# A change to a kernel

A Trainium2 kernel in raw Bass. Each change is traced through the code before it is run; then its result is given, and at the end why.

## The inputs

From the reference program:

~~~python
kernel_name = 'mk_prb_d2_jaxref_r4_c7d531'
~~~

The reference program's inputs, by name, type and shape:

~~~text
L0_attn_hidden_states: float32 [4, 1024, 256]
L0_attn_alpha: float32 [1, 1, 256]
L0_attn_fc_w: float32 [256, 256]
L0_attn_fc_b: float32 [256]
L0_attn_fc_r_w: float32 [256, 256]
L0_attn_fc_r_b: float32 [256]
L0_attn_fc_i_w: float32 [256, 256]
L0_attn_fc_i_b: float32 [256]
L0_attn_fc_gate_w: float32 [256, 256]
L0_attn_fc_gate_b: float32 [256]
L0_attn_norm_w: float32 [256]
L0_attn_norm2_w: float32 [256]
L0_attn_mlp_gate_w: float32 [768, 256]
L0_attn_mlp_gate_b: float32 [768]
L0_attn_mlp_fc_w: float32 [768, 256]
L0_attn_mlp_fc_b: float32 [768]
L0_attn_out_w: float32 [256, 768]
L0_attn_out_b: float32 [256]
L0_ffn_fast_b: float32 [16, 16]
L0_ffn_w_fc: float32 [1024, 256]
L0_ffn_w_proj: float32 [256, 1024]
L0_ffn_u: float32 [1024, 16]
L0_ffn_v: float32 [16, 256]
L0_ffn_gate: float32 []
L1_attn_norm_w: float32 [256]
L1_attn_skip_w: float32 [512, 256]
L1_attn_in_w: float32 [512, 256]
L1_attn_conv_w: float32 [512, 4]
L1_attn_conv_b: float32 [512]
L1_attn_wd1: float32 [64, 512]
L1_attn_wd2: float32 [512, 64]
L1_attn_wd2_b: float32 [512]
L1_attn_wB: float32 [16, 512]
L1_attn_wC: float32 [16, 512]
L1_attn_A_log: float32 [512, 16]
L1_attn_W_D: float32 [512]
L1_attn_out_w: float32 [256, 512]
L1_ffn_gate_w: float32 [256, 8]
L1_ffn_gate_b: float32 [8]
L1_ffn_w1: float32 [8, 256, 2048]
L1_ffn_b1: float32 [8, 2048]
L1_ffn_w2: float32 [8, 1024, 256]
L1_ffn_b2: float32 [8, 256]
~~~

## The kernel

This version passes the check below. Parts that the changes do not touch are left out, as marked.

~~~python
import math
from contextlib import ExitStack
import concourse.bass as bass
from concourse import mybir
P = 128
F32 = mybir.dt.float32
F32R = mybir.dt.float32r
BF16 = mybir.dt.bfloat16
I32 = mybir.dt.int32
U32 = mybir.dt.uint32
ALU = mybir.AluOpType
ACT = mybir.ActivationFunctionType
AX_X = mybir.AxisListType.X
NTOK = 4096
# ... lines 15 to 20 left out
SUB = T // P
# ... lines 22 to 43 left out
TOPK = 2
FF = 1024
KF = FF // P
NJ = NTOK // P
NPICK = TOPK * NJ
S = 256
NT = (NTOK * TOPK + NE * (S - 1)) // S
# ... lines 51 to 56 left out
def layer0(nc, dram):
    for name, shape in (("rec", (NSLOT, REC)), ("ext", (P, NJ, EXT))):
# ... lines 59 to 66 left out
    with ExitStack() as ctx:
# ... lines 68 to 90 left out
        neghalf = sb("neghalf", [P, SUB])
        eps_ln, eps_rms0, eps_rms1 = (sb(f"eps_{n}", [P, SUB]) for n in ("ln", "rms0", "rms1"))
# ... lines 93 to 95 left out
        xt = sb("xt", [P, SUB, D])
        xres = sb("xres", [P, SUB, D])
        xn = sb("xn", [P, SUB, D])
        hn = sb("hn", [P, SUB, D])
        x1 = sb("x1", [P, SUB, D])
        xn1 = sb("xn1", [P, SUB, D])
        xr1 = sb("xr1", [P, SUB, D])
        x1p = sb("x1p", [P, SUB, D])
        stats = sb("stats", [P, SUB, 6])
        mv = sb("mv", [P, SUB, 2])
        stats1 = sb("stats1", [P, SUB, 6])
        seen = sb("seen", [P, SUB])
        mv1 = sb("mv1", [P, SUB, 2])
        small = sb("small", [P, 6, SUB])
        small1 = sb("small1", [P, 6, SUB])
        lg = sb("lg", [P, NCH * SUB, 8])
# ... lines 112 to 220 left out
        def _(pool):
# ... lines 222 to 249 left out
            with pool.Fori(0, NCH) as c:
# ... lines 251 to 256 left out
                pool.tensor_tensor(xres[:], xres[:], brow[:].rearrange("p (o d) -> p o d", o=1).to_broadcast([P, SUB, D]),
# ... lines 258 to 322 left out
        def _(dve):
            dve.memset(eps0[:], EPS_RMS0).then_inc(s_prep, 1)
            def statistics(src, st, mvt, done, base):
                for s in range(SUB):
                    dve.bn_stats(st[:, s], src[:, s]).then_inc(done, 1)
                dve.wait_ge(done, base + SUB)
                dve.tensor_copy(seen[:], st[:, :, 0]).then_inc(done, 1)
                for s in range(SUB):
                    dve.bn_aggr(mvt[:, s], st[:, s]).then_inc(done, 1)
            def centre(src, mvt, sm, done, normed, rms_normed, parts=range(SUB)):
# ... lines 333 to 420 left out
            with dve.Fori(0, NCH) as c:
# ... lines 422 to 456 left out
                for m in range(KM):
# ... lines 458 to 462 left out
                    if m == KM - SUB:
                        dve.wait_ge(s_st, c * 9 + 18)
                        dve.wait_ge(s_pw, c * 7 + 14)
                    if m >= KM - SUB:
                        centre(xt, mv, small, s_ln, xn, hn, [m - (KM - SUB)])
# ... lines 468 to 484 left out
                for s in range(SUB):
# ... lines 486 to 491 left out
                inc_drained(dve.tensor_tensor(lg[:, bass.ds(c * SUB, SUB), :], ps("L")[:, 0:SUB * 8].rearrange("p (s e) -> p s e", e=8),
                                              gb[:].rearrange("p (o e) -> p o e", o=1).to_broadcast([P, SUB, 8]),
                                              ALU.add), "L")
        @block.tensor
        def _(pe):
# ... lines 497 to 519 left out
            first = order.index("XT0")
            after = order.index("N0")
            for b in range(BANKS):
                skipped = sum(1 for p in range(first) if p % BANKS == b)
# ... lines 524 to 537 left out
            def turn(g, src, k, c):
                wait_bank(pe, g, c)
                for s in range(SUB):
# ... lines 541 to 563 left out
            with pe.Fori(0, NCH) as c:
# ... lines 565 to 578 left out
                    product(f"F{m}", (w_fh, w_fl), slice(m * P, (m + 1) * P), (xnTh, xnTl), KD, c,
                            ready=x_ready if m == 0 else None)
                for m in range(KM):
                    for j, name in enumerate(("MG", "MF")):
                        product(f"{name}{m}", (w_mh, w_ml), slice(j * MLP + m * P, j * MLP + (m + 1) * P), (h2h, h2l), KD, c,
                                ready=h2_ready if m + j == 0 else None)
                pe.wait_ge(s_hs2, c * KD + KD)
                for j in range(2):
                    wait_bank(pe, f"O{j}", c)
                    for s in (2 * j, 2 * j + 1):
                        cols = slice(s * P, (s + 1) * P)
                        out = ps(f"O{j}")[:, (s % 2) * D:(s % 2 + 1) * D]
                        for k in range(KD):
                            mm(out[:, k * P:(k + 1) * P], hs2[:, k, cols], ident[:], start=(s % 2 + k == 0), stop=False,
                               skip_group_check=True)
                        for m in range(KH):
                            if s == 0:
                                pe.wait_ge(s_fsq, c * KH + (m + 1))
                            mm(out, fT[:, m, cols], w_j[:, m], start=False, stop=False, skip_group_check=True)
                        for m in range(KM):
                            if s == 0:
                                wait_drained(pe, f"MF{m}", c)
                            last = mm(out, mT[:, m, cols], w_o[:, m], start=False, stop=(s % 2 == 1 and m == KM - 1),
                                      skip_group_check=True)
                    inc_filled(last, f"O{j}")
                project(c)
                pe.wait_ge(s_l1, c * 12 + 8)
                for k in range(KD):
                    turn(f"N{k}", xn1, k, c)
                for k in range(KD):
                    turn(f"Q{k}", xr1, k, c)
                wait_bank(pe, "L", c)
                for s in range(SUB):
                    for k in range(KD):
                        if s == 0:
                            wait_drained(pe, f"N{k}", c)
                        last = mm(ps("L")[:, s * 8:(s + 1) * 8], xn1T[:, k, s * P:(s + 1) * P], gw[:, k],
                                  start=(k == 0), stop=(k == KD - 1))
                inc_filled(last, "L")
LOWZ_STEP = 1 + 2 * KD + 3 + 1
PREP_STEPS = LOWZ_STEP + 2 * (2 + 4 * KD) + 2 + 4 * KH + 2 * KD
E_IN = 512
KE = E_IN // P
NST = 16
DR = 64
TAPS = 4
PAD = TAPS - 1
NSEQ = NTOK // SEQ
V1 = {}
_at = 0
for _name, _n in (("norm_w", KD), ("conv_w", KE * TAPS), ("conv_b", KE), ("dt_b", KE), ("A_log", KE * NST),
                  ("W_D", KE)):
    V1[_name] = _at
    _at += _n
NV1 = _at
def mamba(nc, dram):
    HALF = KE // 2
    NB = 5
    NA = 4
    NG = 4
    NU = 2 * NST
# ... lines 640 to 645 stand in the diff
        p = q - 1 if g[0] == "O" else q + 2 if g[:2] == "IN" else q + 1
        return p if 0 <= p < NCH else None
    slots = [(-2, n) for n in range(24, NU)] + [(q, n) for q in range(-1, NCH) for n in range(NU)]
    order = [(ahead[n], chunk_of(ahead[n], q)) for q, n in slots if n in ahead and chunk_of(ahead[n], q) is not None]
    order += [("O0", NCH - 1), ("O1", NCH - 1)]
    turn = {key: k for k, key in enumerate(order)}
    bT = nc.dram_tensor("scratch_bT", (NCH, NST, T), F32, kind="Internal").ap()
    with ExitStack() as ctx:
        def sb(name, shape, dt=F32):
            return ctx.enter_context(nc.sbuf_tensor("m_" + name, shape, dt))
        def sem(name):
            return ctx.enter_context(nc.semaphore("m_" + name))
        y = ctx.enter_context(nc.psum_tensor("m_y", [P, HALF, T], F32))
        da = [ctx.enter_context(nc.psum_tensor(f"m_da{i}", [P, T], F32)) for i in range(NA)]
        cb = ctx.enter_context(nc.psum_tensor("m_cb", [P, T], F32))
        rb = ctx.enter_context(nc.psum_tensor("m_rb", [P, T], F32))
        w_si = sb("w_si", [P, KD, 2 * E_IN])
        w_x = sb("w_x", [P, KE, DR + 2 * NST])
        w_dt = sb("w_dt", [DR, E_IN])
        w_out = sb("w_out", [P, KE, D])
        vec = sb("vec", [P, NV1])
        A = sb("A", [P, KE * NST])
        ident = sb("ident", [P, P])
        sel = sb("sel", [3 * 2 * NST, NST], BF16)
        xr = sb("xr", [P, KD, T])
        xpad = sb("xpad", [P, KE, PAD + 2 * T])
        spare = sb("spare", [P, 4, KE, T])
        cv, ez, w, lw = spare[:, 1], spare[:, 1], spare[:, 2], spare[:, 3]
        y1 = [[spare[:, 0, 0:HALF], spare[:, 0, HALF:KE]], [sb("y1", [P, HALF, T])[:]] * 2]
        bcr = spare[DR:DR + 2 * NST, 1, KE - 1]
        pk = spare[:, 2:4]
        xs = [sb(f"xs{h}", [P, KE, T]) for h in range(2)]
        sk = [sb(f"sk{h}", [P, KE, T]) for h in range(2)]
        dl = [sb(f"dl{h}", [P, KE, T]) for h in range(2)]
        ux = [sb(f"ux{h}", [P, KE, T]) for h in range(2)]
        drb = sb("drb", [DR + 2 * NST, T])
        dr = drb[0:DR]
        brow = drb[DR:DR + 2 * NST]
        bc3 = [sb(f"bc3{h}", [3 * 2 * NST, T], BF16) for h in range(2)]
        bc2 = spare[DR:DR + 2 * NST, 1, KE - 2].bitcast(BF16)[:, 0:T]
        diag = sb("diag", [P, KE, P])
        bb = sb("bb", [P, 2, NG, T])
        work = sb("work", [P, NB + 4, HALF, T])
        bx, hc = work[:, 0:NB], work[:, NB:NB + 4]
        rows = sb("rows", [P, 2, REC])
        hh = sb("hh", [P, 2, HALF, T])
        mo = sb("mo", [P, 2, D])
        dst = sb("dst", [P, NPICK], I32)
        carry = sb("carry", [P, NST, KE])
        plan = hc.rearrange("p a b t -> p (a b t)")
        used = [0]
        def part(shape, dt=F32):
            n = math.prod(shape[1:])
            at = used[0]
            used[0] += n
            assert used[0] <= plan.shape[1]
            flat = plan[0:shape[0], at:at + n]
            if dt is not F32:
                flat = flat.bitcast(dt)
            names = "abc"[:len(shape) - 1]
            return flat.rearrange(f"p ({' '.join(names)}) -> p {' '.join(names)}", **dict(zip(names, shape[1:])))
        lg, m8, i8 = part([P, NJ, NE]), part([P, NJ, 8]), part([P, NJ, 8], U32)
        pick, oh, wts, ex = part([P, TOPK, NJ]), part([P, NPICK, NE]), part([P, TOPK, NJ]), part([P, 3, NJ])
        upper, ones, io_e, io_m, io_t = part([P, P]), part([P, P]), part([P, NE]), part([P, TMAX]), part([1, NT])
        tot, incl, cmp = part([P, NE, NPICK]), part([P, NE, NPICK]), part([P, NE, TMAX])
        nt, tend, base, dstf = part([P, NE]), part([P, NE]), part([P, NE]), part([P, NPICK])
        before, cmpt, texf, tex = part([P, NPICK, NE]), part([1, NT, NE]), part([1, NT]), part([1, NT], I32)
        ext = part([P, NJ, EXT])
        onesrow = ones[:, 0:NPICK]
        ps_before, ps_total = y[:, 0], y[:, 1]
        vec_in, w_si_in = sem("vec_in"), sem("w_si_in")
        lg_in, s_c0, s_d, s_ex, s_mm, s_out = sem("lg_in"), sem("c0"), sem("d"), sem("ex"), sem("mm"), sem("plan_out")
        w_in, xr_in, mo_out, b_out = sem("w_in"), sem("xr_in"), sem("mo_out"), sem("b_out")
        b_in = [sem(f"b_in{i}") for i in range(2)]
        rows_in, picks_out = [sem(f"rows_in{i}") for i in range(2)], [sem(f"picks_out{i}") for i in range(2)]
        s_id, s_sel, s_pad, s_prep, s_A = sem("s_id"), sem("s_sel"), sem("s_pad"), sem("s_prep"), sem("s_A")
        filled, drained = sem("filled"), sem("drained")
        s_xp, s_pk, s_sum, s_cv, s_silu = sem("s_xp"), sem("s_pk"), sem("s_sum"), sem("s_cv"), sem("s_silu")
        s_row, s_ez, s_ln, s_wm, s_c, s_lw, s_dl, s_ux = (sem("s_row"), sem("s_ez"), sem("s_ln"), sem("s_wm"), sem("s_c"),
                                                         sem("s_lw"), sem("s_dl"), sem("s_ux"))
        s_exp, s_bx, s_cb, s_scan, s_carry, s_hc, s_y = (sem("s_exp"), sem("s_bx"), sem("s_cb"), sem("s_scan"), sem("s_carry"),
                                                         sem("s_hc"), sem("s_y"))
        s_y1, s_diag, s_hi, s_res, s_mid, s_low = (sem("s_y1"), sem("s_diag"), sem("s_hi"), sem("s_res"), sem("s_mid"),
                                                   sem("s_low"))
        block = ctx.enter_context(nc.Block())
        def wait_filled(eng, g, p):
            eng.wait_ge(filled, turn[g, p] + 1)
        def wait_drained(eng, g, p):
            eng.wait_ge(drained, turn[g, p] + 1)
        def conv_w(e, k):
            at = V1["conv_w"] + e * TAPS + k
            return vec[:, at:at + 1]
        def column(name, e):
            return vec[:, V1[name] + e:V1[name] + e + 1]
        def region(p, e):
            at = PAD + (p % 2) * T
            return xpad[:, e, at:at + T]
        w_loads = [(w_x[:, :, 0:DR], dram["w_x"][:, :, 2 * NST:2 * NST + DR]),
                   (w_x[:, :, DR:DR + 2 * NST], dram["w_x"][:, :, 0:2 * NST]), (w_dt[:], dram["w_dt"]),
                   (w_out[:], dram["w_out"])]
        @block.sync
        def _(sp):
            sp.dma_start(lg, dram["logits"]).then_inc(lg_in, 16)
            sp.dma_start(vec[:], dram["vec1"]).then_inc(vec_in, 16)
            sp.dma_start(w_si[:], dram["w_si"]).then_inc(w_si_in, 16)
            sp.dma_start(xr[:], dram["xrT"][0:P]).then_inc(xr_in, 16)
            for tile, src in w_loads:
                sp.dma_start(tile, src).then_inc(w_in, 16)
            def load_rows(j):
                if j >= NJ:
                    return
                if j >= 2:
                    sp.wait_ge(picks_out[j % 2], 16 * TOPK * (j // 2))
                sp.dma_start(rows[:, j % 2, 0:D], dram["xn1"][j * P:(j + 1) * P, :]).then_inc(rows_in[j % 2], 16)
                sp.dma_start(rows[:, j % 2, D:REC], dram["ext"][:, j, :]).then_inc(rows_in[j % 2], 16)
            def load_xr(p):
                wait_filled(sp, "SK3", p - 1)
                sp.dma_start(xr[:], dram["xrT"][p * P:(p + 1) * P]).then_inc(xr_in, 16)
            def store_b(p):
                sp.wait_ge(s_row, p + 1)
                sp.dma_start(bT[p], brow[0:NST]).then_inc(b_out, 16)
            def load_b(G):
                p, j = G // 8, G % 4
                if p >= NCH:
                    return
                if G % 8 == 0:
                    sp.wait_ge(b_out, 16 * (p + 1))
                if G >= 2:
                    sp.wait_ge(s_bx, (G - 1) * NG)
                src = bT[p:p + 1, j * NG:(j + 1) * NG, :].to_broadcast([P, NG, T])
                sp.dma_start(bb[:, G % 2], src).then_inc(b_in[G % 2], 16)
            def store_rows(p, j):
# ... lines 778 to 797 stand in the diff
                if q > 0:
# ... lines 799 to 813 stand in the diff
        @block.gpsimd
        def _(pool):
            identity(pool, ident, s_id)
            pool.memset(sel[:], 0.0).then_inc(s_sel, 1)
            for k in range(3):
                pool.wait_ge(s_sel, k + 1)
                pool.affine_select(out=sel[:], in_=sel[:], compare_op=ALU.not_equal, fill=1.0, base=-(2 * NST * k + NST),
                                   pattern=[[-1, NST]], channel_multiplier=1).then_inc(s_sel, 1)
            pool.memset(xpad[:, :, 0:PAD], 0.0).then_inc(s_pad, 1)
            pool.memset(ones, 1.0).then_inc(s_c0, 1)
            pool.wait_ge(s_c0, 1)
            pool.affine_select(out=upper, in_=ones, compare_op=ALU.is_gt, fill=0.0, base=0, pattern=[[1, P]],
                               channel_multiplier=-1).then_inc(s_c0, 1)
            pool.iota(io_e, pattern=[[1, NE]], base=0, channel_multiplier=0,
                      allow_small_or_imprecise_dtypes=True).then_inc(s_c0, 1)
            pool.iota(io_m, pattern=[[S, TMAX]], base=0, channel_multiplier=0,
                      allow_small_or_imprecise_dtypes=True).then_inc(s_c0, 1)
            pool.iota(ext[:, :, 0].bitcast(I32), pattern=[[P, NJ]], base=T, channel_multiplier=1).then_inc(s_c0, 1)
            pool.iota(io_t, pattern=[[1, NT]], base=0, channel_multiplier=0,
                      allow_small_or_imprecise_dtypes=True).then_inc(s_c0, 1)
            def conv(p, e):
                taps = pk[:, e % 2]
                pool.wait_ge(s_pk, (p * KE + e + 1) * TAPS)
                pool.tensor_tensor(taps[:, 0:2], taps[:, 0:2], taps[:, 2:4], ALU.add).then_inc(s_sum, 1)
                pool.wait_ge(s_sum, p * KE + e + 1)
                pool.tensor_tensor(cv[:, e], taps[:, 0], taps[:, 1], ALU.add).then_inc(s_cv, 1)
            def alone(q, n):
# ... lines 841 to 847 stand in the diff
            def times_x(p, j):
                cols = slice(HALF * j, HALF * (j + 1))
                pool.wait_ge(s_dl, 2 * p + j + 1)
                pool.wait_ge(s_silu, 2 * p + 1)
                pool.tensor_tensor(ux[p % 2][:, cols], dl[p % 2][:, cols], xs[p % 2][:, cols], ALU.mult).then_inc(s_ux, 1)
            def extra(q, n):
                p = q + 1
                if n == 2 and q >= 1:
                    times_x(q, 1)
                if p >= NCH or p < 0:
                    return
                if n in (1, 4, 7, 10):
                    conv(p, n // 3)
                if n == 17:
                    pool.wait_ge(s_row, p + 1)
                    pool.wait_ge(s_hi, p + 1)
                    alone(q, n)
                    pool.tensor_tensor(bcr, brow, bc3[p % 2][DR:DR + 2 * NST], ALU.subtract).then_inc(s_res, 1)
                    pool.wait_ge(s_res, p + 1)
                if n == 21:
                    pool.wait_ge(s_mid, 2 * p + 2)
                    alone(q, n)
                    pool.tensor_tensor(bc3[p % 2][0:2 * NST], bcr, bc2, ALU.subtract).then_inc(s_low, 1)
                    pool.wait_ge(s_low, p + 1)
                if p == 0:
                    return
                if n in (24, 29):
                    j = (n - 24) // 5
                    cols = slice(HALF * j, HALF * (j + 1))
                    pool.wait_ge(s_wm, 4 * p + 2 * j + 2)
                    pool.tensor_tensor(w[:, cols], ez[:, cols], w[:, cols], ALU.subtract).then_inc(s_c, 1)
                if n in (26, 30):
                    j = (n - 26) // 4
                    cols = slice(HALF * j, HALF * (j + 1))
                    pool.wait_ge(s_c, 2 * p + j + 1)
                    pool.wait_ge(s_ln, p + 1)
                    pool.tensor_tensor(lw[:, cols], lw[:, cols], w[:, cols], ALU.add).then_inc(s_lw, 1)
                if n in (27, 31):
                    j = (n - 27) // 4
                    cols = slice(HALF * j, HALF * (j + 1))
                    pool.wait_ge(s_lw, 2 * p + j + 1)
                    pool.tensor_tensor(dl[p % 2][:, cols], lw[:, cols], dl[p % 2][:, cols], ALU.add).then_inc(s_dl, 1)
                if n == 28:
                    times_x(p, 0)
            def inputs(u):
                q, n = u // NU, u % NU
                if n % NST == 0:
                    pool.wait_ge(s_ux, 2 * q + n // NST + 1)
                if n % NG == 0:
                    G = u // NG
                    pool.wait_ge(b_in[G % 2], 16 * (G // 2 + 1))
                if u >= NB:
                    pool.wait_ge(s_scan, (u - NB + 1) * HALF)
                cols = slice(HALF * (n // NST), HALF * (n // NST + 1))
                slot = bb[:, (u // NG) % 2, n % NG:n % NG + 1]
                pool.tensor_tensor(bx[:, u % NB], ux[q % 2][:, cols], slot.to_broadcast([P, HALF, T]), ALU.mult).then_inc(s_bx, 1)
            for n in range(NU):
                extra(-1, n)
            def spread_rows(a):
                j, k = a // TOPK, a % TOPK
                if k == 0:
                    pool.wait_ge(rows_in[j % 2], 32 * (j // 2 + 1))
                at = k * NJ + j
# ... lines 911 to 923 stand in the diff
        @block.scalar
        def _(act):
            act.wait_ge(vec_in, 16)
            act.activation(A[:], vec[:, V1["A_log"]:V1["A_log"] + KE * NST], ACT.Exp).then_inc(s_prep, 1)
            act.wait_ge(s_id, 2)
            for e in range(KE):
                act.activation(diag[:, e], ident[:], ACT.Copy, scale=column("W_D", e)).then_inc(s_diag, 1)
            def take_in(p, e):
                wait_filled(act, f"IN{e}", p)
                act.activation(region(p, e), rb[:], ACT.Copy).then_inc(drained, 1)
            def taps(p, e, half):
                wait_drained(act, f"IN{e}", p)
                if p >= 1:
                    act.wait_ge(s_dl, 2 * p)
                if p * KE + e >= 2:
                    act.wait_ge(s_cv, p * KE + e - 1)
                at = (p % 2) * T
                for k in (0, 1) if half == 0 else (2,):
                    act.activation(pk[:, e % 2, k], xpad[:, e, at + k:at + k + T], ACT.Copy, scale=conv_w(e, k)).then_inc(s_pk, 1)
                if half == 1:
                    act.activation(pk[:, e % 2, PAD], region(p, e), ACT.Identity, scale=conv_w(e, PAD),
                                   bias=column("conv_b", e)).then_inc(s_pk, 1)
            def take_skip(p, e):
                wait_filled(act, f"SK{e}", p)
                if p >= 2:
                    act.wait_ge(s_y1, 2 * (p - 1))
                act.activation(sk[p % 2][:, e], rb[:], ACT.Copy).then_inc(drained, 1)
            def silu(p):
                act.wait_ge(s_cv, (p + 1) * KE)
                wait_drained(act, "SK3", p)
                act.activation(xs[p % 2][:], cv, ACT.Silu).then_inc(s_silu, 1)
                act.activation(sk[p % 2][:], sk[p % 2][:], ACT.Silu).then_inc(s_silu, 1)
            def take_rows(p):
                wait_filled(act, "BD", p)
                if p >= 1:
                    act.wait_ge(b_out, 16 * p)
                    act.wait_ge(s_low, p)
                if p >= 2:
                    act.wait_ge(s_cb, (p - 1) * NU)
                act.activation(brow, rb[DR:DR + 2 * NST], ACT.Copy).then_inc(s_row, 1)
                act.activation(bc3[p % 2][DR:DR + 2 * NST, :], rb[DR:DR + 2 * NST], ACT.Copy).then_inc(s_hi, 1)
                act.activation(dr, rb[0:DR], ACT.Copy).then_inc(drained, 1)
            def take_rest(p):
                act.wait_ge(s_res, p + 1)
                act.activation(bc2, bcr, ACT.Copy).then_inc(s_mid, 1)
                act.wait_ge(s_mid, 2 * p + 1)
                act.activation(bc3[p % 2][2 * NST:4 * NST, :], bc2, ACT.Copy).then_inc(s_mid, 1)
            def take_step(p, e):
                wait_filled(act, f"DT{e}", p)
                if e == HALF:
                    act.wait_ge(s_low, p + 1)
                if p >= 2:
                    act.wait_ge(s_exp, (p - 1) * NU * HALF)
                act.activation(dl[p % 2][:, e], rb[:], ACT.Relu, bias=column("dt_b", e))
                act.activation(ez[:, e], rb[:], ACT.Abs, bias=column("dt_b", e)).then_inc(drained, 1)
            def take_out(p, j):
                wait_filled(act, f"O{j}", p)
                if 2 * p + j >= 1:
                    act.wait_ge(mo_out, 16 * (2 * p + j))
                act.activation(mo[:], rb[:].rearrange("p (s d) -> p s d", s=2), ACT.Copy).then_inc(drained, 1)
# ... lines 984 to 989 left out
                    if n == 0:
                        take_in(p, 3)
                    if n < 12 and n % 3 < 2:
                        taps(p, n // 3, n % 3)
                    if n in (2, 4, 6, 8):
                        take_skip(p, (n - 2) // 2)
                if q > 0 and n in (10, 12):
                    take_out(q - 1, (n - 10) // 2)
                if 0 <= p < NCH:
                    if n == 12:
                        silu(p)
                    if n == 16:
                        take_rows(p)
                    if n == 18:
                        take_rest(p)
                    if n in (18, 20, 22, 24):
                        take_step(p, (n - 18) // 2)
                    if n in (21, 25):
                        half = (n - 21) // 4
                        wait_drained(act, f"DT{2 * half + 1}", p)
                        both = ez[:, HALF * half:HALF * (half + 1)]
                        act.activation(both, both, ACT.Exp, scale=-1.0).then_inc(s_ez, 1)
                    if n == 25:
                        act.wait_ge(s_ez, 2 * p + 2)
                        act.activation(lw, ez, ACT.Ln, bias=1.0).then_inc(s_ln, 1)
                    if n in (22, 26):
                        half = (n - 22) // 4
                        both = slice(HALF * half, HALF * (half + 1))
                        act.wait_ge(s_ez, 2 * p + half + 1)
                        act.activation(w[:, both], ez[:, both], ACT.Identity, bias=1.0).then_inc(s_wm, 1)
                    if n in (23, 27):
                        half = (n - 23) // 4
                        both = slice(HALF * half, HALF * (half + 1))
                        act.wait_ge(s_wm, 4 * p + 2 * half + 1)
                        act.activation(w[:, both], w[:, both], ACT.Identity, bias=-1.0).then_inc(s_wm, 1)
            def decay(u, i):
                q, n = u // NU, u % NU
                if n % NST == 0 and i == 0:
                    act.wait_ge(s_dl, 2 * q + n // NST + 1)
                    act.wait_ge(s_A, 1)
                d = u * HALF + i
                if d >= NA:
                    act.wait_ge(s_scan, d - NA + 1)
                e = HALF * (n // NST) + i
                at = e * NST + n % NST
                act.activation(da[d % NA][:], dl[q % 2][:, e], ACT.Exp, scale=A[:, at:at + 1]).then_inc(s_exp, 1)
            def keep(u):
                q, n = u // NU, u % NU
                if q % 2 == 0:
                    act.wait_ge(s_scan, (u + 1) * HALF)
                    if q >= 2:
                        act.wait_ge(s_scan, (u - NU + 1) * HALF)
                    j = n // NST
                    act.activation(carry[:, n % NST, HALF * j:HALF * (j + 1)], hh[:, u % 2, :, T - 1], ACT.Copy).then_inc(s_carry, 1)
            act.wait_ge(s_pad, 1)
            for q, n in slots[:8 + NU]:
                if (q, n) == (-1, 27):
                    extra(q, n)
                    for u in range(2):
                        decay(u, 0)
# ... lines 1050 to 1056 stand in the diff
                if u + 2 < STEPS:
                    decay(u + 2, 0)
                keep(u)
                if u + 2 < STEPS:
                    decay(u + 2, 1)
                extra(u // NU, u % NU)
            for j in range(2):
                take_out(NCH - 1, j)
        @block.vector
        def _(dve):
            done = [0]
            def step(ins, wait=True):
                ins.then_inc(s_d, 1)
                done[0] += 1
                if wait:
                    dve.wait_ge(s_d, done[0])
            def over(row, k):
                return row.rearrange("p (o n) -> p o n", o=1).to_broadcast([row.shape[0], k, row.shape[1]])
            dve.wait_ge(lg_in, 16)
            for j in range(NJ):
                step(dve.max(m8[:, j], lg[:, j]), False)
            dve.wait_ge(s_prep, 1)
            dve.tensor_scalar(A[:], A[:], -1.0, None, ALU.mult).then_inc(s_A, 1)
            dve.wait_ge(vec_in, 16)
            dve.wait_ge(w_si_in, 16)
            for k in range(KD):
                dve.tensor_scalar(w_si[:, k], w_si[:, k], vec[:, V1["norm_w"] + k:V1["norm_w"] + k + 1], None,
                                  ALU.mult).then_inc(s_prep, 1)
            dve.wait_ge(s_d, NJ)
            for j in range(NJ):
                step(dve.max_index(i8[:, j], m8[:, j], lg[:, j]), False)
            step(dve.tensor_tensor(ex[:, 0], m8[:, :, 1], m8[:, :, 0], ALU.subtract))
            step(dve.tensor_copy(pick, i8[:, :, 0:TOPK].rearrange("p j k -> p k j")))
            dve.wait_ge(s_c0, 6)
            picks = pick.rearrange("p k (j o) -> p (k j) o", o=1).to_broadcast([P, NPICK, NE])
            step(dve.tensor_tensor(oh, picks, over(io_e, NPICK), ALU.is_equal))
            dve.wait_ge(s_ex, 1)
            step(dve.tensor_scalar(ex[:, 2], ex[:, 1], 1.0, None, ALU.add))
            step(dve.reciprocal(wts[:, 0], ex[:, 2]))
            step(dve.tensor_tensor(wts[:, 1], ex[:, 1], wts[:, 0], ALU.mult))
            step(dve.tensor_copy(ext[:, :, 1], wts[:, 1]), False)
            step(dve.tensor_tensor(ext[:, :, 2], wts[:, 0], wts[:, 1], ALU.subtract), False)
            step(dve.tensor_copy(ext[:, :, 3], pick[:, 0]), False)
            dve.wait_ge(s_d, done[0])
            dve.wait_ge(s_mm, 2)
            step(dve.tensor_copy(tot, ps_total.rearrange("p (a e) -> p e a", e=NE)))
            for e in range(NE):
                step(dve.tensor_tensor_scan(incl[:, e], onesrow, tot[:, e], 0.0, ALU.mult, ALU.add), False)
            dve.wait_ge(s_d, done[0])
            step(dve.tensor_tensor(cmp, over(io_m, NE), incl[:, :, NPICK - 1:NPICK].to_broadcast([P, NE, TMAX]), ALU.is_lt))
            step(dve.tensor_reduce(nt, cmp, AX_X, ALU.add))
            step(dve.tensor_tensor_scan(tend, ones[:, 0:NE], nt, 0.0, ALU.mult, ALU.add))
            step(dve.tensor_tensor(base, tend, nt, ALU.subtract))
            step(dve.tensor_scalar(base, base, float(S), None, ALU.mult))
            step(dve.tensor_tensor(incl, incl, tot, ALU.subtract))
            step(dve.tensor_tensor(before, ps_before.rearrange("p (a e) -> p a e", e=NE),
                                   incl.rearrange("p e a -> p a e"), ALU.add))
            step(dve.tensor_tensor(before, before, over(base, NPICK), ALU.add))
            step(dve.tensor_tensor(before, before, oh, ALU.mult))
            step(dve.tensor_reduce(dstf, before, AX_X, ALU.add))
# ... lines 1117 to 1135 left out
            def finish(p, j):
                u = p * NU + (j + 1) * NST
# ... lines 1138 to 1142 left out
            for u in range(STEPS):
                q, n = u // NU, u % NU
# ... lines 1145 to 1148 left out
                if u >= 2 and ((u - 2) // NU) % 2 == 0:
                    dve.wait_ge(s_carry, (u - 2) // NU // 2 * NU + (u - 2) % NU + 1)
# ... lines 1151 to 1161 left out
                    dve.wait_ge(s_out, 32)
                dve.tensor_tensor(hc[:, u % 4], hh[:, u % 2],
                                  cb[:].rearrange("p (o t) -> p o t", o=1).to_broadcast([P, HALF, T]), ALU.mult).then_inc(s_hc, 1)
                if n == 0 and q > 0:
                    finish(q - 1, 1)
                if n == NST:
                    finish(q, 0)
            finish(NCH - 1, 1)
        @block.tensor
        def _(pe):
            mm = pe.matmul
            pe.wait_ge(w_si_in, 16)
            pe.wait_ge(s_prep, 1 + KD)
            pe.wait_ge(s_id, 2)
            pe.wait_ge(s_sel, 4)
            pe.wait_ge(s_diag, KE)
            def piece(g, p):
                if turn[g, p] > 0:
                    pe.wait_ge(drained, turn[g, p])
                if g[:2] in ("IN", "SK"):
                    e = int(g[2:])
                    if g == "IN0":
                        pe.wait_ge(xr_in, p * 16 + 16)
                    col = (E_IN if g[:2] == "IN" else 0) + e * P
                    for k in range(KD):
                        last = mm(rb[:], w_si[:, k, col:col + P], xr[:, k], start=(k == 0), stop=(k == KD - 1))
                elif g == "BD":
                    if p == 0:
                        pe.wait_ge(w_in, 16 * len(w_loads))
                    pe.wait_ge(s_silu, 2 * p + 1)
                    for e in range(KE):
                        last = mm(rb[0:DR + 2 * NST, :], w_x[:, e], xs[p % 2][:, e], start=(e == 0), stop=(e == KE - 1))
                elif g[:2] == "DT":
                    e = int(g[2:])
                    wait_drained(pe, "BD", p)
                    last = mm(rb[:], w_dt[:, e * P:(e + 1) * P], dr, start=True, stop=True)
                else:
                    j = int(g[1:])
                    pe.wait_ge(s_y1, 2 * p + 2)
                    for s in (2 * j, 2 * j + 1):
                        for e in range(KE):
                            last = mm(rb[:, (s % 2) * D:(s % 2 + 1) * D], y1[e // HALF][p % 2][:, e % HALF, s * P:(s + 1) * P], w_out[:, e],
                                      start=(e == 0 and s % 2 == 0), stop=(e == KE - 1 and s % 2 == 1), skip_group_check=True)
                last.then_inc(filled, 1)
            def pieces(q, n):
                if n in ahead:
                    p = chunk_of(ahead[n], q)
                    if p is not None:
                        piece(ahead[n], p)
            def spread(u):
                q, n = u // NU, u % NU
                if n == 0:
                    pe.wait_ge(s_low, q + 1)
                    pe.wait_ge(s_hi, q + 1)
                    pe.wait_ge(s_mid, 2 * q + 2)
                if u >= 1:
                    pe.wait_ge(s_hc, u)
                at = n % NST
                mm(cb[:], sel[:, at:at + 1].to_broadcast([3 * 2 * NST, P]), bc3[q % 2][:], start=True, stop=True).then_inc(s_cb, 1)
            for q, n in slots[:8 + NU]:
# ... lines 1222 to 1228 stand in the diff
                    mm(ps_before, upper, r, start=True, stop=True).then_inc(s_mm, 1)
                    mm(ps_total, ones, r, start=True, stop=True).then_inc(s_mm, 1)
            for u in range(STEPS):
                q, n = u // NU, u % NU
                j = n // NST
                pe.wait_ge(s_hc, u + 1)
                if u + 1 < STEPS:
                    spread(u + 1)
                if n % NST == 0:
                    if u > 0:
                        pe.wait_ge(s_y1, u // NST)
                    pe.wait_ge(s_silu, 2 * q + 1)
                    for i in range(HALF):
                        e = HALF * j + i
                        mm(y[:, i], diag[:, e], xs[q % 2][:, e], start=True, stop=False)
                for i in range(HALF):
                    last = mm(y[:, i], ident[:], hc[:, u % 4, i], start=False, stop=(n % NST == NST - 1))
                last.then_inc(s_y, 1)
                pieces(q, n)
            for j in range(2):
                piece(f"O{j}", NCH - 1)
def routing(nc, dram):
    pass
D_STEPS = 2 * NJ + 3 + 6 + 1 + NE + 15
PAIRS = KF // 2
SPLITS = 2 * PAIRS
def experts(nc, dram):
    with ExitStack() as ctx:
        def sb(name, shape, dt=F32):
            return ctx.enter_context(nc.sbuf_tensor("e_" + name, shape, dt))
        def sem(name):
            return ctx.enter_context(nc.semaphore("e_" + name))
        NS = S // P
        HR = 4
        TURN_AT, ROWS_AT = 2, 4
        turned = [ctx.enter_context(nc.psum_tensor(f"e_turned{i}", [P, KD, S], F32)) for i in range(2)]
        hbank = [ctx.enter_context(nc.psum_tensor(f"e_h{i}", [P, 2, S], F32)) for i in range(HR)]
        obank = [ctx.enter_context(nc.psum_tensor(f"e_o{i}", [P, NS, D], F32)) for i in range(2)]
        ident = sb("ident", [P, P])
        tex = sb("tex", [1, NT], I32)
        w1 = [sb(f"w1{i}", [P, KD, 2 * FF]) for i in range(2)]
        w2 = [sb(f"w2{i}", [P, KF, D]) for i in range(2)]
        w1h, w1l, w2h, w2l = ([sb(f"{n}{i}", shape, F32R) for i in range(2)] for n, shape in
                              (("w1h", [P, KD, 2 * FF]), ("w1l", [P, KD, 2 * FF]), ("w2h", [P, KF, D]), ("w2l", [P, KF, D])))
        b1 = [sb(f"b1{i}", [P, 2 * KF]) for i in range(2)]
        b2 = [sb(f"b2{i}", [P, D]) for i in range(2)]
        xg = [sb(f"xg{i}", [P, NS, REC]) for i in range(2)]
        xTh, xTl = ([sb(f"{n}{i}", [P, KD, S], F32R) for i in range(2)] for n in ("xTh", "xTl"))
        sg = sb("sg", [P, 2, S])
        ac = sb("ac", [P, 2, S])
        ach, acl = ([sb(f"{n}{i}", [P, KF, S], F32R) for i in range(2)] for n in ("ach", "acl"))
        yo = [sb(f"yo{i}", [P, NS, D]) for i in range(2)]
        texb, texf = sb("texb", [P, NT], I32), sb("texf", [P, NT, 1])
        place = [sb(f"place{i}", [P, NS], I32) for i in range(2)]
        share = [sb(f"share{i}", [P, NS, 1]) for i in range(2)]
        tex_in, s_id = sem("tex_in"), sem("id")
        texb_in, s_texf, s_place, s_share, s_w, s_yw = (sem("texb_in"), sem("texf"), sem("place"), sem("share"), sem("w"),
                                                        sem("yw"))
        w_in = [sem(f"w_in{i}") for i in range(2)]
        x_in = [sem(f"x_in{i}") for i in range(2)]
# ... lines 1289 to 1343 left out
        def _(sp):
# ... lines 1345 to 1353 left out
            def load_rows(t, i):
                sp.wait_ge(s_turn, t + 1)
                sp.wait_ge(s_w, t + 1)
                sp.dma_start(xg[i][:], dram["rec"][bass.ds(t * S, S), :].rearrange("(s p) d -> p s d", p=P)).then_inc(x_in[i], 16)
# ... lines 1358 to 1367 left out
            for t in range(2):
                load_rows(t, t)
# ... lines 1370 to 1374 left out
            load_rows(2, 0)
            load_b1(2, 0)
            load_weights(3, 1)
            load_rows(3, 1)
            load_b1(3, 1)
            with sp.Fori(0, NT // 2 - 2) as g:
                for i in range(2):
                    load_weights(g * 2 + (4 + i), i)
                    load_rows(g * 2 + (4 + i), i)
# ... lines 1384 to 1386 left out
            load_rows(NT - 1, 0)
# ... lines 1388 to 1484 left out
        def _(pe):
# ... lines 1486 to 1495 left out
            def first(t, i, m):
# ... lines 1497 to 1516 left out
            def tile(t, g, i, follows):
                pe.wait_ge(s_xTl, t + 1)
                for m in range(KF):
                    first(t, i, m)
# ... lines 1521 to 1528 left out
def combine(nc, dram, out):
    with ExitStack() as ctx:
# ... lines 1531 to 1534 left out
        xa = sb("xa", [P, NJ, D])
        mo = sb("mo", [P, NJ, D])
# ... lines 1537 to 1540 left out
        def _(sp):
            for c in range(NCH):
                for tile, src in ((xa, dram["x1p"]), (mo, dram["mo"][T:, :])):
                    sp.dma_start(tile[:, c * SUB:(c + 1) * SUB], src[c * T:(c + 1) * T, :].rearrange("(s p) d -> p s d", p=P)).then_inc(x_in[c], 16)
            for c in range(NCH):
                sp.wait_ge(s_add, c + 1)
                sp.dma_start(out[c * T:(c + 1) * T, :].rearrange("(s p) d -> p s d", p=P), xa[:, c * SUB:(c + 1) * SUB]).then_inc(out_done, 16)
            sp.wait_ge(out_done, 16 * NCH)
        @block.vector
        def _(dve):
            for c in range(NCH):
                cs = slice(c * SUB, (c + 1) * SUB)
# ... lines 1553 to 1599 left out
def program(nc, dram, out):
    dram = dict(dram)
    for name, shape, dt in (("x1p", (NTOK, D), F32), ("xn1", (NTOK, D), F32), ("xrT", (NCH * P, KD, T), F32),
                            ("logits", (P, NJ, NE), F32), ("mo", (T + NTOK, D), F32), ("xg", (NSLOT, D), F32),
                            ("yg", (NSLOT, D), F32), ("dst", (P, NPICK), I32), ("tex", (1, NT), I32),
                            ("wts", (P, NPICK), F32)):
# ... lines 1606 to 1611 left out
~~~

## The check

Each version is built for the chip and then run in the instruction-level simulator with its race detector on. The run must end, and the outputs must be finite and agree with the reference within bounds. A version can fail by a data race, a semaphore race, a deadlock, NaN or inf, wrong values, a read of memory that it has not written, or a refusal by the build. The simulator fills memory that was never written with NaN and refuses most reads of bytes that still belong to an earlier tile.

## Change 1, to the kernel above

~~~diff
--- before.py
+++ after.py
@@ -640,6 +640,7 @@
     STEPS = NCH * NU
     C0 = DR + NST
     AHEAD = 3
+    PRE = 14
     ahead = {2 * k: g for k, g in enumerate(("SK0", "SK1", "SK2", "SK3", "O0", "O1", None, "BD", "DT0", "DT1", "DT2", "DT3",
                                              "IN0", "IN1", "IN2", "IN3")) if g}
     def chunk_of(g, q):
@@ -778,20 +779,27 @@
                 wait_drained(sp, f"O{j}", p)
                 at = T + p * T + 2 * j * P
                 sp.dma_start(dram["mo"][at:at + 2 * P, :].rearrange("(s p) d -> p s d", p=P), mo[:]).then_inc(mo_out, 16)
-            load_xr(1)
-            store_b(0)
             sp.wait_ge(s_d, D_STEPS)
             sp.dma_start(dram["ext"], ext).then_inc(s_out, 16)
             sp.dma_start(dram["tex"], tex).then_inc(s_out, 16)
             sp.wait_ge(s_out, 32)
             load_rows(0)
             load_rows(1)
+            load_xr(1)
+            store_b(0)
             load_b(0)
             load_b(1)
+            for j in range(2, PRE // TOPK):
+                load_rows(j)
+            def more_rows(at):
+                for j in range(PRE // TOPK, NJ):
+                    first = 5 * (TOPK * j - PRE) + 2
+                    if at + 8 <= first < at + 16 or (at == 0 and first < 8):
+                        load_rows(j)
             for q in range(NCH):
                 load_b(8 * q + 2)
                 load_b(8 * q + 3)
-                load_rows(SUB * q + 2)
+                more_rows(32 * q + 0)
                 if q + 2 < NCH:
                     load_xr(q + 2)
                 load_b(8 * q + 4)
@@ -799,15 +807,15 @@
                     store_rows(q - 1, 0)
                     store_rows(q - 1, 1)
                 load_b(8 * q + 5)
-                load_rows(SUB * q + 3)
+                more_rows(32 * q + 8)
                 if q + 1 < NCH:
                     store_b(q + 1)
                 load_b(8 * q + 6)
                 load_b(8 * q + 7)
-                load_rows(SUB * q + 4)
+                more_rows(32 * q + 16)
                 load_b(8 * q + 8)
                 load_b(8 * q + 9)
-                load_rows(SUB * q + 5)
+                more_rows(32 * q + 24)
             store_rows(NCH - 1, 0)
             store_rows(NCH - 1, 1)
             sp.wait_ge(mo_out, 32 * NCH)
@@ -841,7 +849,7 @@
                 pool.wait_ge(s_cv, (q + 2) * KE)
                 if q >= 0:
                     pool.wait_ge(s_bx, min(q * NU + n + AHEAD + 1, STEPS))
-                    stores = [a // TOPK % 2 for a in range((q * NU + n + 2) // 4)]
+                    stores = [a // TOPK % 2 for a in range(PRE + (q * NU + n + 3) // 5)]
                     for i in range(2):
                         if i in stores:
                             pool.wait_ge(picks_out[i], 16 * stores.count(i))
@@ -911,13 +919,15 @@
                 pool.indirect_dma_start(dram["rec"][:, :], bass.IndirectOffsetOnAxis(ap=dst[:, at:at + 1], axis=0),
                                         rows[:, j % 2, :], None).then_inc(picks_out[j % 2], 16)
             pool.wait_ge(s_d, D_STEPS)
+            for a in range(PRE):
+                spread_rows(a)
             for u in range(AHEAD):
                 inputs(u)
             for u in range(STEPS):
                 if u + AHEAD < STEPS:
                     inputs(u + AHEAD)
-                if u % 4 == 2:
-                    spread_rows(u // 4)
+                if u % 5 == 2 and PRE + u // 5 < NPICK:
+                    spread_rows(PRE + u // 5)
                 extra(u // NU, u % NU)
             for i in range(2):
                 pool.wait_ge(picks_out[i], 16 * NPICK // 2)
@@ -1050,7 +1060,7 @@
                         decay(u, 1)
                     continue
                 extra(q, n)
-                if (q, n) == (-1, 9):
+                if (q, n) == (-2, 28):
                     act.wait_ge(s_d, 2 * NJ + 1)
                     act.activation(ex[:, 1], ex[:, 0], ACT.Exp).then_inc(s_ex, 1)
             for u in range(STEPS):
@@ -1222,7 +1232,7 @@
                 if (q, n) == (-1, 24):
                     spread(0)
                 pieces(q, n)
-                if (q, n) == (-1, 6):
+                if (q, n) == (-2, 30):
                     pe.wait_ge(s_c0, 6)
                     pe.wait_ge(s_d, 2 * NJ + 1 + 1 + 1)
                     r = oh.rearrange("p a e -> p (a e)")
~~~

### Trace

1. Hunks, in diff order.
 - H1 adds `PRE = 14`.
 - H2 (SP) moves `load_xr(1)` and `store_b(0)` behind the plan stores, adds `load_rows(2..6)`, and replaces the fixed `load_rows(SUB * q + ...)` calls by `more_rows(at)`. It touches rows, xr, bb, `picks_out`, `rows_in`, `s_bx` and `b_out`.
 - H3 is the second half of the SP loop, with `more_rows` at 8, 16 and 24.
 - H4 (Pool `alone`) changes the count of scatters to await.
 - H5 (Pool) issues 14 scatters before `inputs`, then one every 5 steps.
 - H6 (ACT) moves the plan's Exp from slot (-1, 9) to (-2, 28).
 - H7 (PE) moves the plan's matmuls from (-1, 6) to (-2, 30).

2. Sizes. NTOK = 4096, and one PSUM bank per `[P, T]` F32 tile fits T = 512. That gives SUB 4, NCH 8, NJ 32, NPICK 64, NU 32, STEPS 256. `NG = 4`, `NB = 5`, `AHEAD = 3` and `TOPK = 2` are printed.

3. H6: are the operands of the earlier Exp ready, and can ACT reach it? ACT waits `s_d >= 2 * NJ + 1` = 65, which is 32 max, 32 max_index and the subtract into `ex[:, 0]`. DVE reaches 65 after `s_prep`, `vec_in` and `w_si_in`, and ACT's A activation has been issued by then. DVE needs nothing from ACT between 65 and `dve.wait_ge(s_ex, 1)`. No cycle arises in the printed lines.

4. H7: PE at (-2, 30) waits `s_c0 >= 6` and `s_d >= 67`. The six `s_c0` increments are memset, upper, io_e, io_m, ext and io_t. The value 67 is the write of oh. DVE gets there without PE. The results go to `y[:, 0]` and `y[:, 1]`, whose next matmul writer is u = 0, much later. IN3 of chunk 0 before it needs the drain of IN2 by ACT. ACT's only new stop is step 3's wait, which DVE meets alone. The slot placement of `take_in` for 0..2 is left out.

5. H2, moved loads. PE needs `xr_in >= 32` for IN0 of chunk 1 at (-1, 24). SP now issues `load_xr(1)` after `s_d` reaches D_STEPS and `s_out` reaches 32. The plan depends on the PE matmuls at (-2, 30) and the Exp at (-2, 28), both ahead of (-1, 24), so the load is reachable. `load_xr(1)` keeps `wait_filled(sp, "SK3", 0)`, so xr is not overwritten under a read. `store_b(0)` keeps `s_row >= 1`, and `take_rows(1)` waits `b_out >= 16` before rewriting brow.

6. H5, the prefix. Pool completes `extra(-1, n)`, waits D_STEPS, then runs a = 0..13, hence j = 0..6. SP issues rows 0 and 1, then `load_xr(1)`, `store_b(0)`, `load_b(0)` and `load_b(1)`. For G = 0 and 1 there is no `s_bx` wait. Next come `load_rows(2)` to `load_rows(6)`, each waiting for the picks of j-2: row 6 needs `picks_out[0] >= 16 * 2 * 3` = 96, from j = 0, 2, 4. These are a = 0, 1, 4, 5, 8, 9, all in the prefix. The prefix therefore ends. After it `rows_in[1]` holds 32 * 3 = 96, from j = 1, 3, 5.

7. Semaphore reuse in that prefix: `rows_in[i]` gets a new pair only after both scatters of the previous tile on that slot complete, and Pool issues those scatters only after its wait. The full 32 per tile is awaited, which meets the Trainium skill's DMA page: only the full count means landed data. No two waits are met by mixed increments here.

8. H4: the scatters issued through step u number PRE plus the v <= u with v % 5 == 2, which is 14 + (u + 3) // 5. At u = 2 this is 15; at u = 1 it is 14. The last `alone` is q = 6, n = 21, u = 213, giving 57, below 64. The count agrees with the Pool loop.

9. `more_rows` coverage: `first = 5 * (2j - 14) + 2` = 10(j - 7) + 2. j = 7 gives 2 and falls under `at == 0 and first < 8`. j = 8 gives 12, also at 0. j = 9 gives 22, at 8. j = 10 gives 32, at 24. j = 31 gives 242, at 232 = 32 * 7 + 8. Each j from 7 to 31 is loaded once and in order.

10. Is each row loaded early enough against SP's own waits? At q = 0, SP runs `load_b(2)`, `load_b(3)`, then `more_rows(0)`. `load_b(G)` has `sp.wait_ge(s_bx, (G - 1) * NG)`: G = 2 waits for 4 and G = 3 waits for 8. `s_bx` rises by one for each `inputs(u)`.
 Pool after the prefix: `inputs(0..2)` brings `s_bx` to 3. u = 0 runs `inputs(3)`, so 4, and `load_b(2)` passes. u = 1 runs `inputs(4)`, so 5. u = 2 runs `inputs(5)`, so 6, and then `u % 5 == 2` gives `spread_rows(14)`.

11. `spread_rows(14)`: j = 7, k = 0, so `pool.wait_ge(rows_in[1], 32 * (3 + 1))` = 128. The semaphore holds 96. The missing 32 come only from `load_rows(7)`, issued inside `more_rows(0)`, behind `load_b(3)` in SP's program. SP stands at `s_bx >= 8`, which needs `inputs(6)` and `inputs(7)`, issued by Pool at u = 3 and u = 4, behind `spread_rows(14)`. Pool waits on SP and SP waits on Pool. `s_bx` stops at 6.

12. Could anything else raise either semaphore? `s_bx` is incremented only in `inputs` and `rows_in` only in `load_rows`, in the printed lines. The prefix range `range(2, PRE // TOPK)` ends at 6, so row 7 was not loaded earlier. Before the change, the first scatter needing a row past 1 was a = 4 at u = 18, long after `s_bx` passed 8, so the same SP order held no cycle.

13. Later points: at q = 1, `load_b(11)` waits for `s_bx >= 40`, reached by `inputs(39)` at u = 36. On the way is u = 32, the first scatter of j = 10, loaded at point 24 of q = 0. Only the first tile after the prefix is caught.

14. Weighing: ordering, counts and plan timing hold up, and the fault is the circular wait of step 11. It depends on no timing, because both waits lie in fixed program order, and it is met at step 2 of the scan, before any output of this layer is complete. The forecast is a deadlock of Pool and SP, with DVE, PE and ACT stalling behind them.

Verdict before the run: it deadlocks (chance of passing: 2 in 100).

### Result

The version deadlocked.

~~~text
DeadlockException: Deadlock detected!
simulate(): machine quiescent with 8 timeline(s) still parked — deadlock:
  Core 0: PL waits for SP, SP waits for PL.
  The program has branches, so an instruction said to be still to come may never run.
  Core 0: PL is stuck at I-1855 (RegisterMove, just before kernel.py:919): m_rows_in1 (Sem170) is 96 and must be >= 128. SP I-1476 (DMACopy, kernel.py:760) would add 16, but comes 1 instruction after I-1474, where SP is stuck; 25 more instructions would add to it.
  Core 0: SP is stuck at I-1474 (DMACopy, kernel.py:777): m_s_bx (Sem194) is 6 and must be >= 8. PL I-1858 (TensorTensor, kernel.py:911) would add 1, but comes 2 instructions after I-1855, where PL is stuck; 249 more instructions would add to it.
  Core 0: ACT is stuck at I-3130 (Activation, kernel.py:1045): m_s_scan (Sem196) is 12 and must be >= 13. DVE I-5459 (TensorScalarPtr, kernel.py:1165) would add 1, but comes 2 instructions after I-5457, where DVE is stuck; 499 more instructions would add to it.
  Core 0: DVE is stuck at I-5457 (EventSemaphore, just before kernel.py:1165): m_s_bx (Sem194) is 6 and must be >= 7. PL I-1858 (TensorTensor, kernel.py:911) would add 1, but comes 2 instructions after I-1855, where PL is stuck; 249 more instructions would add to it.
  Core 0: PE is stuck at I-8254 (EventSemaphore, just before kernel.py:1230): m_s_hc (Sem198) is 6 and must be >= 7. DVE I-5465 (TensorTensor, kernel.py:1173) would add 1, but comes 5 instructions after I-5457, where DVE is
~~~

## Trying a fix

Step 11 found this: PL's line shows `m_rows_in1` at 96 of 128, SP's `m_s_bx` at 6 of 8; the printed message is cut in PE's line. Row 7 must be loaded ahead of `load_b(3)`; `load_rows(7)` needs only prefix scatters, so the early loop fits.

~~~diff
--- before.py
+++ after.py
@@ -790,10 +790,10 @@
             load_b(0)
             load_b(1)
-            for j in range(2, PRE // TOPK):
+            for j in range(2, PRE // TOPK + 1):
                 load_rows(j)
             def more_rows(at):
-                for j in range(PRE // TOPK, NJ):
+                for j in range(PRE // TOPK + 1, NJ):
                     first = 5 * (TOPK * j - PRE) + 2
-                    if at + 8 <= first < at + 16 or (at == 0 and first < 8):
+                    if at + 8 <= first < at + 16:
                         load_rows(j)
             for q in range(NCH):
~~~

`load_rows(7)` waits for `picks_out[1] >= 96`, met by prefix tiles 1, 3 and 5, so `rows_in[1]` reaches 128 without another `s_bx` increment. Rows 8 to 31 each keep one load, ahead of their scatters: `more_rows(at)` follows a wait met by step `at + 4`, while `first >= at + 8`. The extra load overlaps no unfinished scatter. The remaining risk is a later fault that the deadlock hid, in the scan or left-out lines. Chance of passing: 87 in 100.

The patched version passed the check.

The run confirms that the cycle is gone and that scan and outputs pass; the patched version was not run on a chip. The patch cures the fault and keeps the change, but `load_b(2)` now also stands behind tile 5's scatters. "Row 7 must be loaded ahead of `load_b(3)`" holds for Pool's present order; a later scatter 14 would also do. The bound `at + 4` covers the `s_bx` waits only; that SP's other waits ahead of `more_rows`, such as those in `load_xr`, `store_rows` and `store_b`, close no cycle rests on the passing run. "The extra load overlaps no unfinished scatter" holds for its slot; tile 6's may still run.

## Why change 1 failed

Each queue runs in program order, so a wait is unsatisfiable when the signal for it stands behind a wait on the waiter's own later work. The Trainium skill's page on debugging hangs lists unsatisfiable semaphore waits as a cause. Before the change, the late first scatter of row 2 protected the same order on SP. Both waits stand in fixed program order, so a chip would hang too (not run).

The trace in hindsight. Step 11 decided it, on the counts of step 10; both hold, and so does step 12's account of the kernel before the change.

Step 14 goes too far with "before any output of this layer is complete": SP waits for `s_out` to reach 32 before `load_rows(0)`, so the stores of `ext` and `tex` had landed by then.

Step 4 left the slots of `take_in` 0 to 2 open as unprinted, and step 3 limited itself to the printed lines. The run reached the scan, so the earlier Exp and the earlier plan matmuls did not deadlock. The patched version keeps both moves and passes, which also supports steps 8 and 13, and step 9 from j = 8 on.

To carry over. When consumers are moved ahead of a loop and the rest keep a new cadence, take each item, beginning with the first after the prefix, and list every wait that its producer's queue meets before issuing it. No signal that such a wait needs may stand, directly or through another queue, behind the consumer's wait for that item.
